# A change to a kernel

A Trainium2 kernel in raw Bass for eight cores. Each change is traced through the code before it is run; then its result is given, and at the end why.

## The inputs

From the reference program:

~~~python
kernel_name = 'mk_recurrent_d1_jaxref_2048_693f77'
~~~

The reference program's inputs, by name, type and shape, before any split over the cores:

~~~text
L0_attn_u: float32 [8, 2048, 2048]
L0_attn_W_in: float32 [10272, 2048]
L0_attn_W_out: float32 [2048, 4096]
L0_ffn_w1: float32 [8192, 2048]
L0_ffn_b1: float32 [8192]
L0_ffn_ln_g: float32 [8192]
L0_ffn_ln_b: float32 [8192]
L0_ffn_w2: float32 [2048, 8192]
L0_ffn_b2: float32 [2048]
~~~

## The kernel

This version passes the check below. Parts that the changes do not touch are left out, as marked.

~~~python
import numpy as np
from contextlib import ExitStack
import concourse.bass as bass
import concourse.mybir as mybir
from concourse.bass_utils import run_bass_kernel_spmd
F32 = mybir.dt.float32
BF16 = mybir.dt.bfloat16
F8 = mybir.dt.float8e4
AF = mybir.ActivationFunctionType
ALU = mybir.AluOpType
AX = mybir.AxisListType
MAGIC = 12582912.0
SC_ATT = 0.08838834764831845
NEG_HALF = -0.5
EPS = 1e-5
T, D, DI = 2048, 2048, 8192
NT, ND = 16, 16
# ... lines 18 to 20 left out
def build_nc():
    nc = bass.Bass("TRN2", target_bir_lowering=False)
    ctx = ExitStack()
    def inp(name, shape, dtype=F32):
        return nc.dram_tensor(name, shape, dtype, kind="ExternalInput").ap()
    def scr(name, shape, dtype):
        return nc.dram_tensor(name, shape, dtype, kind="Internal").ap()
    x_h = inp("x", [T, D])
    wv_h = inp("wv", [128, ND * 1024])
    wkq_h = inp("wkq", [10, 128, ND * 512])
    wout_h = inp("woutT", [4096, D])
    w1_h = inp("w1T", [D, DI])
    w2_h = inp("w2T", [DI, D])
    b1_h = inp("b1", [1, DI])
    g2_h = inp("lng", [1, DI])
    bb2_h = inp("lnb", [1, DI])
    b2_h = inp("b2", [1, D])
    cos_h = inp("cosT", [128, T])
    sin_h = inp("sinT", [128, T])
    tri_h = inp("trimask", [128, 1024])
    id_h = inp("ident", [128, 128])
    y_h = nc.dram_tensor("y", [T, D], F32, kind="ExternalOutput").ap()
    xq1_sc = scr("xq1_sc", [NT, 128, D], BF16)
    q_sc = scr("q_sc", [NKV, 128, NT, 4, 128], BF16)
    at_sc = scr("at_sc", [NT, 128, 4096], BF16)
    s_sc = scr("s_sc", [NT, 128, D], BF16)
    h_sc = scr("h_sc", [NT, 128, DI], F32)
    xq2_sc = scr("xq2_sc", [NT, 128, DI], BF16)
    w1t_sc = scr("w1t_sc", [8, 128, ND * 1024], F8)
# ... lines 50 to 57 stand in the diff
            sems[name] = ctx.enter_context(nc.semaphore(name))
        return sems[name]
    def sb(stack, name, shape, dtype, **kw):
        return stack.enter_context(nc.sbuf_tensor(name, shape, dtype, **kw))
    def pst(stack, name, shape, dtype):
        return stack.enter_context(nc.psum_tensor(name, shape, dtype))
    cpool = sb(ctx, "cpool", [128, 4], F32)
    nc.const_aps.register(F32, SC_ATT, cpool[:, 0:1])
    nc.const_aps.register(F32, NEG_HALF, cpool[:, 1:2])
# ... lines 67 to 72 stand in the diff
    c1c = sb(ctx, "c1c", [128, NT], F32)
    c2i = sb(ctx, "c2i", [128, 32], F32)
# ... lines 75 to 85 stand in the diff
    wv = sb(pa, "wv_sb", [128, ND * 1024], BF16)
    xld = [sb(pa, f"xld{j}", [128, D], F32) for j in range(3)]
# ... lines 88 to 94 stand in the diff
    pTq = [pst(pa, f"pTq{j}", [128, 1024], BF16) for j in range(2)]
    pV = [pst(pa, f"pV{j}", [128, 512], F32) for j in range(4)]
    pa.close()
    k_fm = sb(kv_ctx, "k_fm", [128, NKV * T], BF16, side="right")
    p2 = ExitStack()
# ... lines 100 to 106 stand in the diff
    pPr = [pst(p2, f"pPr{j}", [128, 1024], F32) for j in range(4)]
    p2.close()
    xn_ctx.close()
    p3 = ExitStack()
    qbuf = [sb(p3, f"qbuf{j}", [128, 4096], BF16) for j in range(2)]
    Pp = [sb(p3, f"Pp{j}", [128, 1024], BF16) for j in range(2)]
# ... lines 113 to 120 stand in the diff
    p3.close()
    kv_ctx.close()
    po = ExitStack()
    wob = [sb(po, f"wob{j}", [128, 32 * 512], BF16, side="right")
           for j in range(1)]
    pf = ExitStack()
    xq1b = sb(pf, "xq1b", [128, ND * T], BF16)
    w1b = [sb(pf, f"w1b{j}", [128, ND * 1024], F8) for j in range(2)]
    b1b = [sb(pf, f"b1b{j}", [128, 1024], F32) for j in range(2)]
# ... lines 130 to 137 stand in the diff
    pf.close()
    wob.append(sb(po, "wob1", [128, 32 * 512], BF16, side="right"))
    at = [sb(po, f"at{j}", [128, 4096], BF16) for j in range(3)]
    sst = [sb(po, f"sst{j}", [128, 512], BF16) for j in range(2)]
    gjunk = sb(po, "gjunk", [128, 2048], F8)
    gb2 = [sb(po, f"gb2{j}", [128, 4096], F32) for j in range(2)]
# ... lines 144 to 153 left out
    w2r = sb(pm, "w2r", [128, NOC * D], F8)
    x2q = [sb(pm, f"x2q{j}", [128, NOC * 128], BF16) for j in range(2)]
    b2bc = sb(pm, "b2bc", [128, D], F32)
    mz = [sb(pm, f"mz{j}", [128, D], F32) for j in range(2)]
    xcb = sb(pm, "xcb", [128, D], F32)
    scb = sb(pm, "scb", [128, D], BF16)
# ... lines 160 to 162 left out
        e.drain().then_inc(S("bar"), 1)
        e.wait_ge(S("bar"), 5 * k)
    def A_sync(s):
        def xload(i):
            if i >= 3:
                s.wait_ge(S("a_q"), i - 2)
# ... lines 169 to 195 stand in the diff
        def cols(i):
            b0 = 12 * (i % 2)
            return lambda k: stc[:, b0 + k:b0 + k + 1]
        def stats(i):
            c, bu = cols(i), xld[i % 3]
            v.wait_ge(S(f"a_x{i % 3}"), 16 * (i // 3 + 1))
# ... lines 202 to 208 left out
            v.tensor_scalar_add(c(VEPS), c(VAR), EPS).then_inc(S("a_var"), 1)
        def turned_q(i):
            xq_v = xqst[:].rearrange("p (dc t) -> p dc t", dc=ND)
# ... lines 212 to 221 left out
        for i in range(NT):
            c, bu = cols(i), xld[i % 3]
            v.wait_ge(S("a_inv"), i + 1)
            v.tensor_scalar(bu[:], bu[:], c(MU), c(INV), ALU.subtract,
                            ALU.mult)
# ... lines 227 to 230 left out
            v.tensor_scalar_add(c(M2E), c(M2E), EPS).then_inc(S("a_xn"), 1)
            v.reduce_max(c(MX), bu[:], AX.X, apply_absolute_value=True)
            v.wait_ge(S("a_rst"), i + 1)
            v.drain()
            m1 = m1c[:, i:i + 1]
            v.tensor_mul(m1, c(RST), c(MX))
            v.drain()
            v.tensor_scalar_max(m1, m1, EPS)
# ... lines 239 to 249 left out
            v.tensor_scalar(xqbf[:], bu[:], MAGIC, MAGIC, ALU.add,
                            ALU.subtract).then_inc(S("a_q"), 1)
        turned_q(NT - 1)
        barrier(v, 1)
    def A_act(s):
# ... lines 255 to 257 left out
        xn_v = xn_fm[:].rearrange("p (dc t) -> p dc t", dc=ND)
        def turned_x(i):
            for g in range(2):
                s.wait_ge(S("a_tn"), 2 * i + g + 1)
                s.copy(xn_v[:, g * 8:(g + 1) * 8, i * 128:(i + 1) * 128],
                       pTx[g][:].rearrange("p (j t) -> p j t", j=8)
                       ).then_inc(S("a_en"), 1)
        v_v = v_km[:].rearrange("p (kvh t) -> p kvh t", kvh=NKV)
        def v_out(i):
            for k in range(2):
                s.wait_ge(S("a_vmm"), 2 * i + k + 1)
                s.copy(v_v[:, 4 * k:4 * k + 4, i * 128:(i + 1) * 128],
# ... lines 270 to 281 stand in the diff
            s.activation(c(LNV), c(VEPS), AF.Ln)
            s.drain()
            s.activation(c(INV), c(LNV), AF.Exp,
                         scale=NEG_HALF).then_inc(S("a_inv"), 1)
            s.wait_ge(S("a_xn"), i + 1)
            s.activation(c(LNM), c(M2E), AF.Ln)
            s.drain()
            s.activation(c(RST), c(LNM), AF.Exp,
                         scale=NEG_HALF).then_inc(S("a_rst"), 1)
            if i >= 2:
                s.wait_ge(S("a_tn"), 2 * (i - 1))
            s.copy(xnbf[i % 2][:], bu[:]).then_inc(S("a_bf"), 1)
            s.wait_ge(S("a_qs"), i + 1)
# ... lines 295 to 304 stand in the diff
        for i in range(NT - 4, NT):
            v_out(i)
        barrier(s, 1)
    def A_pe(t):
        def turn_q(i):
            t.wait_ge(S("a_q"), i + 1)
            for g in range(2):
                if i >= 1:
                    t.wait_ge(S("a_eq"), 2 * (i - 1) + g + 1)
                for j in range(8):
                    dc = g * 8 + j
                    ins = t.transpose(pTq[g][:, j * 128:(j + 1) * 128],
                                      xqbf[:, dc * 128:(dc + 1) * 128],
                                      identb[:])
# ... lines 319 to 325 stand in the diff
                if u >= 4:
                    t.wait_ge(S("a_vev"), u - 3)
                for dc in range(ND):
                    ins = t.matmul(pV[u % 4][:],
                                   xn_fm[:, dc * T + i * 128:
                                         dc * T + (i + 1) * 128],
                                   wv[:, dc * 1024 + k * 512:
                                      dc * 1024 + (k + 1) * 512],
                                   start=(dc == 0), stop=(dc == ND - 1))
# ... lines 335 to 346 left out
                ins.then_inc(S("a_tn"), 1)
            if i >= 1:
                turn_q(i - 1)
            if i >= 3:
                proj_v(i - 3)
        turn_q(NT - 1)
# ... lines 353 to 359 stand in the diff
        g.wait_ge(S("a_st"), 16 * NT)
        barrier(g, 1)
# ... lines 362 to 389 stand in the diff
                for nb in range(2):
                    ins = t.matmul(
                        pPr[u % 4][:, nb * 512:(nb + 1) * 512],
                        wpr[b % 2][:, dc * 512 + h * 128:
                                   dc * 512 + (h + 1) * 128],
                        xn_fm[:, dc * T + tb * 1024 + nb * 512:
                              dc * T + tb * 1024 + (nb + 1) * 512],
                        start=(dc == 0), stop=(dc == ND - 1))
            ins.then_inc(S("p_mm"), 1)
        barrier(t, 2)
    def P_vec(v):
        v.wait_ge(S("rope_ld"), 32)
        for u in range(80):
            b, h, tb = u // 8, (u % 8) // 2, u % 2
            ps = pPr[u % 4]
            sl = slice(tb * 1024, (tb + 1) * 1024)
            if b < 2:
                kvh = b * 4 + h
                dst = k_fm[:, kvh * T + tb * 1024:kvh * T + (tb + 1) * 1024]
            else:
                dst = qstg[u % 2][:]
            v.wait_ge(S("p_mm"), u + 1)
            if u >= 18:
                v.wait_ge(S(f"p_st{u % 2}"), 16 * ((u - 16) // 2))
            v.drain()
            v.tensor_mul(a32[:], ps[:], cosT[:, sl])
            v.tensor_mul(b32[0:64, :], ps[64:128, :], ssT[0:64, sl])
            v.tensor_mul(b32[64:128, :], ps[0:64, :], ssT[64:128, sl])
            v.drain()
# ... lines 419 to 426 stand in the diff
                                                     qt=8)
                        ).then_inc(S(f"p_st{u % 2}"), 16)
# ... lines 429 to 574 stand in the diff
            s.dma_start(out=qbuf[qt % 2][:].rearrange("p (kvh f) -> p kvh f",
                                                      kvh=NKV),
# ... lines 577 to 588 stand in the diff
            qb = qbuf[qt % 2]
            if kt == 0 and kvp == 0:
                t.wait_ge(S(f"f_q{qt % 2}"), 16 * (qt // 2 + 1))
            if g >= 2:
                t.wait_ge(S("f_exp"), g - 1)
            for j in range(2):
                kvh = 2 * kvp + j
                ins = t.matmul(pS[g % 2][:, j * 512:(j + 1) * 512],
                               k_fm[:, kvh * T + kt * 128:
                                    kvh * T + (kt + 1) * 128],
                               qb[:, kvh * 512:(kvh + 1) * 512],
                               start=True, stop=True)
            ins.then_inc(S("f_s"), 1)
        def attend(a, kt):
            qt, kvp = blocks[a]
# ... lines 604 to 609 stand in the diff
                t.matmul(pAV[:, j * 512:(j + 1) * 512],
                         v_km[:, (kvh * 16 + kt) * 128:
                              (kvh * 16 + kt + 1) * 128],
                         Pp[g % 2][:, j * 512:(j + 1) * 512],
                         start=(kt == 0), stop=(kt == qt))
            for j in range(2):
                ins = t.matmul(pZ[:, j * 512:(j + 1) * 512], ones_bf[:],
                               Pp[g % 2][:, j * 512:(j + 1) * 512],
                               start=(kt == 0), stop=(kt == qt))
            ins.then_inc(S("f_av"), 1)
        for a, (qt, kvp) in enumerate(blocks):
            for kt in range(qt + 1):
                scores(a, kt)
                if kt >= 1:
                    attend(a, kt - 1)
# ... lines 625 to 630 stand in the diff
            v.tensor_tensor(pS[g % 2][:], pS[g % 2][:], tri2[:],
                            ALU.add).then_inc(S("f_mask"), 1)
            v.wait_ge(S("f_zr"), a + 1)
            if a >= 2:
# ... lines 635 to 643 stand in the diff
                g = step0[a] + kt
                if kt == qt:
                    s.wait_ge(S("f_mask"), a + 1)
                else:
                    s.wait_ge(S("f_s"), g + 1)
                if g >= 2:
                    s.wait_ge(S("f_av"), g - 1)
                s.activation(Pp[g % 2][:], pS[g % 2][:], AF.Exp,
                             scale=SC_ATT).then_inc(S("f_exp"), 1)
            s.wait_ge(S("f_av"), step0[a] + qt + 1)
            s.activation(zl[:], pZ[:], AF.Ln)
            s.drain()
            if a >= 1:
# ... lines 657 to 737 stand in the diff
            v.wait_ge(S(f"w2_st{c % 2}"), 16 * (c // 2))
        v.tensor_single_scalar(tb[:], buf[:], wsc[:, 4:5], ALU.is_lt,
                               saturate=False)
        v.drain()
        v.scalar_tensor_tensor(tb[:], buf[:], wsc[:, 3:4], tb[:], ALU.is_gt,
# ... lines 743 to 749 stand in the diff
        def w1_block(bp):
            if bp >= 2:
                s.wait_ge(S("h_mm"), (bp - 1) * NT)
                s.wait_ge(S("h_ev"), (bp - 1) * NT)
            s.dma_start(out=w1b[bp % 2][:], in_=w1t_sc[bp]
                        ).then_inc(S(f"h_w{bp % 2}"), 16)
            s.dma_start(out=b1b[bp % 2][:],
                        in_=b1_h[0, bp * 1024:(bp + 1) * 1024]
                        .partition_broadcast(128)
                        ).then_inc(S(f"h_b{bp % 2}"), 16)
# ... lines 760 to 762 left out
                        .rearrange("p (qt f) -> p qt f", qt=4),
                        in_=xq1_sc[4 * q:4 * q + 4].rearrange(
                            "qt d f -> d qt f")
                        ).then_inc(S(f"h_x{q}"), 16)
        w1_block(1)
        n = 0
# ... lines 769 to 781 stand in the diff
            bp, qt = u // NT, u % NT
            if qt == 0:
                t.wait_ge(S(f"h_w{bp % 2}"), 16 * (bp // 2 + 1))
            if bp == 0 and qt % 4 == 0:
# ... lines 786 to 791 stand in the diff
                                   xq1b[:, qt * D + dc * 128:
                                        qt * D + (dc + 1) * 128],
                                   w1b[bp % 2][:, dc * 1024 + nb * 512:
                                               dc * 1024 + (nb + 1) * 512],
                                   start=(dc == 0), stop=(dc == ND - 1))
            ins.then_inc(S("h_mm"), 1)
        barrier(t, 4)
    def H_vec(v):
        def stats(b):
            v.wait_ge(S("h_gl"), 4 * (b + 1))
            for i in range(4):
                u = 4 * b + i
                bp, qt = u // NT, u % NT
                for nb in range(2):
                    k = (qt * 16 + bp * 2 + nb) * 6
# ... lines 807 to 810 left out
        for u in range(NUH):
            bp, qt = u // NT, u % NT
            b, i = u // 4, u % 4
            if qt == 0:
                v.wait_ge(S(f"h_b{bp % 2}"), 16 * (bp // 2 + 1))
            if i == 0 and b >= 2:
                v.wait_ge(S(f"h_st{b % 2}"), 16 * (b // 2))
                v.drain()
            v.wait_ge(S("h_mm"), u + 1)
            v.scalar_tensor_tensor(abuf[b % 2][:, i * 1024:(i + 1) * 1024],
                                   pF[u % 4][:], c1c[:, qt:qt + 1],
                                   b1b[bp % 2][:],
# ... lines 823 to 831 stand in the diff
        v.drain()
        for qt in range(NT):
            v.bn_aggr(agg[:, 2 * qt:2 * qt + 2],
                      hst[:, qt * 96:(qt + 1) * 96])
        v.drain()
        ag_v = agg[:].rearrange("p (qt k) -> p k qt", k=2)
        v.tensor_copy(mv[:, 0:16], ag_v[:, 0, :])
        v.tensor_scalar_add(mv[:, 16:32], ag_v[:, 1, :],
                            EPS).then_inc(S("h_var"), 1)
        while c < 64:
# ... lines 842 to 844 left out
    def H_act(s):
        c = 0
        for b in range(NBAT):
            ab = abuf[b % 2]
            for i in range(4):
                s.wait_ge(S("h_ev"), 4 * b + i + 1)
                s.activation(ab[:, i * 1024:(i + 1) * 1024],
                             ab[:, i * 1024:(i + 1) * 1024], AF.Silu)
            s.drain()
            for i in range(4):
# ... lines 855 to 864 stand in the diff
        s.activation(mv[:, 16:32], mv[:, 16:32], AF.Exp,
                     scale=NEG_HALF).then_inc(S("h_inv"), 1)
        barrier(s, 4)
    def H_pool(g):
        g.dma_start(out=wob[0][:].rearrange("p (h o) -> p h o", h=32),
                    in_=wout_h[:, 0:512].rearrange("(h p) o -> p h o", p=128)
                    ).then_inc(S("o_w0"), 16)
        def h_store(b):
            bp, qg = b // 4, b % 4
            g.wait_ge(S("h_gl"), 4 * (b + 1))
            g.dma_start(out=h_sc[4 * qg:4 * qg + 4, :,
                                 bp * 1024:(bp + 1) * 1024].rearrange(
                                     "q p o -> p q o"),
                        in_=abuf[b % 2][:].rearrange("p (q o) -> p q o", q=4)
# ... lines 879 to 891 stand in the diff
            c += 1
        for j in range(2):
            g.wait_ge(S(f"h_st{j}"), 16 * (NBAT // 2))
            g.wait_ge(S(f"w2_st{j}"), 16 * 32)
        g.wait_ge(S("h_inv"), 1)
        g.dma_start(out=mv_sc[:, :], in_=mv[:]).then_inc(S("h_mv"), 16)
        g.wait_ge(S("h_mv"), 16)
        barrier(g, 4)
    NS = 32
# ... lines 901 to 907 left out
    def O_load(s, u):
        s.dma_start(out=at[u % 3][:], in_=at_sc[u % NT]
                    ).then_inc(S(f"o_a{u % 3}"), 16)
    def G_sync(s):
# ... lines 912 to 919 left out
        for j, row in enumerate((g2_h, bb2_h)):
# ... lines 921 to 924 left out
        for k in range(1, NS):
            G_load(s, k)
        barrier(s, 5)
    def G_pe(t):
# ... lines 929 to 954 left out
        for k in range(NS - 3, NS):
# ... lines 956 to 958 left out
    def G_vec(v):
# ... lines 960 to 962 left out
        def affine(k):
            a, qt, th = ga[k % 3], k // 2, k % 2
            v.wait_ge(S(f"g_h{k % 3}"), 16 * (k // 3 + 1))
            v.scalar_tensor_tensor(a[:], a[:],
                                   mv2[:, th * 32 + qt:th * 32 + qt + 1],
                                   gb2[0][:], ALU.subtract, ALU.mult)
            v.drain()
            v.scalar_tensor_tensor(a[:], a[:],
                                   mv2[:, th * 32 + 16 + qt:
                                       th * 32 + 17 + qt],
                                   gb2[1][:], ALU.mult, ALU.add
                                   ).then_inc(S("g_y"), 1)
        def peak(k):
            v.drain()
            v.reduce_max(sc(k, 1), ga[k % 3][:], AX.X,
                         apply_absolute_value=True)
        def fold(k):
# ... lines 980 to 982 left out
            v.tensor_tensor(sc(k, 0), sc(k, 0), gs2[:, k % 2:k % 2 + 1],
                            ALU.add)
# ... lines 985 to 987 left out
            v.tensor_tensor(gst[:, b0 + 4:b0 + 5], sc(k, 0), sc(k, 2),
                            ALU.add)
            v.tensor_tensor(sc(k, 5), sc(k, 1), sc(k, 3), ALU.max)
            v.drain()
            v.tensor_scalar(sc(k, 4), sc(k, 4), 1.0 / DI, EPS, ALU.mult,
                            ALU.add).then_inc(S("g_ex"), 1)
        def scales(k):
            v.wait_ge(S("g_rst"), k + 1)
            v.tensor_scalar(sc(k, 5), sc(k, 5), sc(k, 6), EPS, ALU.mult,
# ... lines 997 to 999 left out
            v.tensor_scalar(c2i[:, cc:cc + 1], sc(k, 5), wsc[:, 5:6],
                            1.0 / 127.0, ALU.mult, ALU.mult)
            v.reciprocal(sc(k, 5), sc(k, 5))
            v.drain()
            v.tensor_scalar(sc(k, 7), sc(k, 6), sc(k, 5), 127.0, ALU.mult,
                            ALU.mult).then_inc(S("g_qs"), 1)
        def level(k):
# ... lines 1007 to 1009 left out
            v.tensor_single_scalar(gxq[k % 2][:], ga[k % 3][:], MAGIC,
                                   ALU.subtract).then_inc(S("g_xq"), 1)
# ... lines 1012 to 1015 left out
        for k in range(NS):
# ... lines 1017 to 1024 left out
        fold(NS - 1)
        level(NS - 2)
        scales(NS - 1)
        level(NS - 1)
        barrier(v, 5)
    def G_act(s):
# ... lines 1031 to 1033 left out
        def o_out(u):
# ... lines 1035 to 1037 left out
            s.copy(sst[u % 2][:], pO[u % 4][:]).then_inc(S("o_ev"), 1)
            if u + 3 < 64:
                O_load(s, u + 3)
        def turned(k):
# ... lines 1042 to 1044 left out
            for g in range(4):
                s.wait_ge(S("g_tr"), 4 * k + g + 1)
                s.copy(x2_v[:, :, :, 8 * g:8 * g + 8],
                       pT[g][:].rearrange("p (j t h) -> p t h j", j=8, h=2)
                       ).then_inc(S("g_te"), 1)
        def square(k):
# ... lines 1051 to 1054 left out
            s.activation(gjunk[:], ga[k % 3][:, 0:2048], AF.Square, saturate=False,
                         accum_out=sc(k, 0))
            s.drain()
            s.activation(gjunk[:], ga[k % 3][:, 2048:4096], AF.Square, saturate=False,
                         accum_out=gs2[:, k % 2:k % 2 + 1]
# ... lines 1060 to 1072 left out
        for k in range(NS):
# ... lines 1074 to 1086 left out
        rsq(NS - 1)
        shift(NS - 1)
        while u < 64:
            o_out(u)
            u += 1
        for k in range(NS - 3, NS):
            turned(k)
        barrier(s, 5)
    def G_pool(g):
# ... lines 1096 to 1107 left out
        def q_store(k):
            g.wait_ge(S("g_te"), 4 * (k + 1))
            g.dma_start(out=xq2_sc[k // 2, :, (k % 2) * 4096:
                                   (k % 2 + 1) * 4096],
                        in_=x2st[k % 2][:]).then_inc(S(f"g_st{k % 2}"), 16)
# ... lines 1113 to 1129 stand in the diff
        g.wait_ge(S("g_c2"), 16)
        for j in range(2):
            g.wait_ge(S(f"g_st{j}"), 16 * 16)
        for j in range(2):
            g.wait_ge(S(f"o_st{j}"), 16 * 32)
# ... lines 1135 to 1149 left out
        for qt in range(2, NT):
            acts(qt)
    def M_pe(t):
        for qt in range(NT):
# ... lines 1154 to 1157 left out
            for oc in range(NOC):
                if qt == 0 and oc % 4 == 0:
                    t.wait_ge(S(f"m_w{oc // 4}"), 16)
                for db in range(4):
                    ins = t.matmul(pM[2 * (qt % 2) + db // 2][
                                       :, (db % 2) * 512:(db % 2 + 1) * 512],
                                   x2_v[:, oc],
                                   w2r[:, oc * D + db * 512:
                                       oc * D + (db + 1) * 512],
# ... lines 1167 to 1169 left out
    def M_vec(v):
        v.wait_ge(S("m_c2"), 32)
        v.wait_ge(S("m_b2"), 16)
        for qt in range(NT):
# ... lines 1174 to 1176 left out
            for k in range(2):
                v.wait_ge(S("m_mm"), 2 * qt + k + 1)
                v.scalar_tensor_tensor(z[:, k * 1024:(k + 1) * 1024],
# ... lines 1180 to 1182 left out
                                       ALU.mult, ALU.add
# ... lines 1184 to 1191 left out
        for qt in range(NT):
# ... lines 1193 to 1203 left out
        for qt in range(NT):
# ... lines 1205 to 1260 left out
    ctx.close()
    return nc
def _rope_tables():
# ... lines 1264 to 1269 left out
    cos = np.cos(emb).astype(np.float32).T.copy()
    sin = np.sin(emb).astype(np.float32).T.copy()
    ss = sin.copy()
    ss[0:64] = -sin[0:64]
    return np.ascontiguousarray(cos), np.ascontiguousarray(ss)
def kernel(L0_attn_u, L0_attn_W_in, L0_attn_W_out, L0_ffn_w1, L0_ffn_b1,
# ... lines 1276 to 1278 left out
    wv = np.ascontiguousarray(
        w_in[4096:5120].reshape(1024, ND, 128).transpose(2, 1, 0)
        .reshape(128, ND * 1024))
    wkq = np.ascontiguousarray(
        w_in[5120:10240].reshape(10, 512, ND, 128).transpose(0, 3, 2, 1)
        .reshape(10, 128, ND * 512))
# ... lines 1285 to 1288 left out
    b1 = np.asarray(L0_ffn_b1, dtype=np.float32).reshape(1, DI)
    lng = np.asarray(L0_ffn_ln_g, dtype=np.float32).reshape(1, DI)
    lnb = np.asarray(L0_ffn_ln_b, dtype=np.float32).reshape(1, DI)
    b2 = np.asarray(L0_ffn_b2, dtype=np.float32).reshape(1, D)
# ... lines 1293 to 1299 left out
    for i in range(nb):
        in_maps.append(dict(
            x=np.ascontiguousarray(np.asarray(L0_attn_u[i],
                                              dtype=np.float32)),
            wv=wv, wkq=wkq, woutT=woutT, w1T=w1T, w2T=w2T, b1=b1, lng=lng,
# ... lines 1305 to 1310 left out
~~~

## The check

Each version is built for the chip and then run in the instruction-level simulator with its race detector on. The run must end, and the outputs must be finite and agree with the reference within bounds. A version can fail by a data race, a semaphore race, a deadlock, NaN or inf, wrong values, a read of memory that it has not written, or a refusal by the build. The simulator fills memory that was never written with NaN and refuses most reads of bytes that still belong to an earlier tile.

## Change 1, to the kernel above

~~~diff
--- before.py
+++ after.py
@@ -50,8 +50,6 @@
     w2t_sc = scr("w2t_sc", [128, NOC, D], F8)
     mv_sc = scr("mv_sc", [128, 32], F32)
     c2_sc = scr("c2_sc", [128, 32], F32)
-    wfold_sc = scr("wfold_sc", [2, 32], F32)
-    wrep_sc = scr("wrep_sc", [2, 128, 3], F32)
     sems = {}
     def S(name):
         if name not in sems:
@@ -67,6 +65,7 @@
     nc.const_aps.register(F32, -1.0, cpool[:, 2:3])
     nc.const_aps.register(F32, MAGIC, cpool[:, 3:4])
     ones_bf = sb(ctx, "ones_bf", [128, 128], BF16)
+    ones_f = sb(ctx, "ones_f", [128, 128], F32)
     identb = sb(ctx, "identb", [128, 128], BF16)
     identf = sb(ctx, "identf", [128, 128], F32)
     m1c = sb(ctx, "m1c", [128, NT], F32)
@@ -75,11 +74,11 @@
     c2c = sb(ctx, "c2c", [128, NT], F32)
     mv = sb(ctx, "mv", [128, 32], F32)
     wsc = sb(ctx, "wsc", [128, 8], F32)
-    srow = sb(ctx, "srow_w", [1, 96], F32)
     wacc = sb(ctx, "wacc", [128, 8], F32)
+    w1part = sb(ctx, "w1part", [128, 64], F32)
+    w2part = sb(ctx, "w2part", [128, 64], F32)
     kv_ctx = ExitStack()
     v_km = sb(kv_ctx, "v_km", [128, NKV * T], BF16, side="right")
-    tri2 = sb(kv_ctx, "tri2", [128, 1024], F32, side="right")
     xn_ctx = ExitStack()
     xn_fm = sb(xn_ctx, "xn_fm", [128, ND * T], BF16)
     pa = ExitStack()
@@ -88,7 +87,7 @@
     xnbf = [sb(pa, f"xnbf{j}", [128, D], BF16) for j in range(2)]
     xqbf = sb(pa, "xqbf", [128, D], BF16)
     xqst = sb(pa, "xqst", [128, D], BF16)
-    wstg = [sb(pa, f"wstg{j}", [128, 1024], F32) for j in range(2)]
+    w1a = [sb(pa, f"w1a{j}", [128, 2048], F32) for j in range(2)]
     bnst = sb(pa, "bnst", [128, 24], F32)
     stc = sb(pa, "stc", [128, 2 * 12], F32)
     pTx = [pst(pa, f"pTx{j}", [128, 1024], BF16) for j in range(2)]
@@ -100,7 +99,7 @@
     wpr = [sb(p2, f"wpr{j}", [128, ND * 512], BF16) for j in range(2)]
     cosT = sb(p2, "cosT_sb", [128, T], F32)
     ssT = sb(p2, "ssT_sb", [128, T], F32)
-    wst2 = [sb(p2, f"wst2{j}", [128, 1024], F32) for j in range(3)]
+    w1p = [sb(p2, f"w1p{j}", [128, 2048], F32) for j in range(2)]
     a32 = sb(p2, "a32", [128, 1024], F32)
     b32 = sb(p2, "b32", [128, 1024], F32)
     qstg = [sb(p2, f"qstg{j}", [128, 1024], BF16) for j in range(2)]
@@ -113,8 +112,9 @@
     zl = sb(p3, "zl", [128, 1024], F32)
     zr = sb(p3, "zr", [128, 1024], F32)
     atile = [sb(p3, f"atile{j}", [128, 1024], BF16) for j in range(2)]
-    wch1 = [sb(p3, f"wch1_{j}", [128, DI], F32) for j in range(2)]
-    tern1 = [sb(p3, f"tern1_{j}", [128, DI], F8) for j in range(2)]
+    tri2 = sb(p3, "tri2", [128, 1024], F32)
+    wch1 = [sb(p3, f"wch1_{j}", [128, 4096], F32) for j in range(2)]
+    tern1 = [sb(p3, f"tern1_{j}", [128, 4096], F8) for j in range(2)]
     pS = [pst(p3, f"pS{j}", [128, 1024], F32) for j in range(2)]
     pAV = pst(p3, "pAV", [128, 1024], F32)
     pZ = pst(p3, "pZ", [128, 1024], F32)
@@ -130,8 +130,6 @@
     abuf = [sb(pf, f"abuf{j}", [128, 4096], F32) for j in range(2)]
     wch2 = [sb(pf, f"wch2_{j}", [128, D], F32) for j in range(2)]
     tern2 = [sb(pf, f"tern2_{j}", [128, D], F8) for j in range(2)]
-    wjunk = sb(pf, "wjunk", [128, D], BF16)
-    wpart = sb(pf, "wpart", [128, 64], F32)
     hst = sb(pf, "hst", [128, NT * 96], F32)
     agg = sb(pf, "agg", [128, 2 * NT], F32)
     pF = [pst(pf, f"pF{j}", [128, 1024], F32) for j in range(4)]
@@ -169,27 +167,20 @@
             s.dma_start(out=xld[i % 3][:],
                         in_=x_h[i * 128:(i + 1) * 128, :]
                         ).then_inc(S(f"a_x{i % 3}"), 16)
-        def wload(n):
-            if n >= 2:
-                s.wait_ge(S("a_cast"), n - 1)
-            s.dma_start(out=wstg[n % 2][:],
-                        in_=wv_h[:, n * 1024:(n + 1) * 1024]
-                        ).then_inc(S(f"a_w{n % 2}"), 16)
         xload(0)
         s.dma_start(out=identf[:], in_=id_h[:, :]).then_inc(S("ident_ld"), 16)
         xload(1)
-        wload(0)
-        wload(1)
         xload(2)
-        for n in range(2, ND):
-            wload(n)
-        s.dma_start(out=tri2[:], in_=tri_h[:, :]).then_inc(S("const_ld"), 16)
         for i in range(3, NT):
             xload(i)
-        s.wait_ge(S("const_ld"), 16)
+            for n in range(2 * (i - 3), 2 * (i - 2)):
+                if n >= 2:
+                    s.wait_ge(S("w1_sum"), n - 1)
+                w1_piece(s, w1a[n % 2], n)
         barrier(s, 1)
     def A_vec(v):
         v.memset(ones_bf[:], 1.0)
+        v.memset(ones_f[:], 1.0)
         v.memset(cpool[:, 0:1], SC_ATT)
         v.memset(cpool[:, 2:3], -1.0)
         v.memset(cpool[:, 1:2], NEG_HALF).then_inc(S("const_v"), 1)
@@ -270,12 +261,7 @@
                        pV[(2 * i + k) % 4][:].rearrange("p (j t) -> p j t",
                                                         j=4)
                        ).then_inc(S("a_vev"), 1)
-        def cast(n):
-            s.wait_ge(S(f"a_w{n % 2}"), 16 * (n // 2 + 1))
-            s.copy(wv[:, n * 1024:(n + 1) * 1024], wstg[n % 2][:]
-                   ).then_inc(S("a_cast"), 1)
         s.wait_ge(S("const_v"), 1)
-        n = 0
         for i in range(NT):
             c, bu = cols(i), xld[i % 3]
             s.wait_ge(S("a_var"), i + 1)
@@ -295,10 +281,9 @@
             s.mul(bu[:], bu[:], c(QS)).then_inc(S("a_tqs"), 1)
             if i >= 1:
                 turned_x(i - 1)
-            for k in range(6):
-                if n < ND:
-                    cast(n)
-                    n += 1
+            if i >= 3:
+                for n in range(2 * (i - 3), 2 * (i - 2)):
+                    w1_sum(s, w1a[n % 2], n)
             if i >= 4:
                 v_out(i - 4)
         turned_x(NT - 1)
@@ -319,7 +304,8 @@
                 ins.then_inc(S("a_tq"), 1)
         def proj_v(i):
             if i == 0:
-                t.wait_ge(S("a_cast"), ND)
+                for n in range(4):
+                    t.wait_ge(S(f"a_w{n}"), 16)
             t.wait_ge(S("a_en"), 2 * (i + 1))
             for k in range(2):
                 u = 2 * i + k
@@ -353,7 +339,21 @@
         for i in range(NT - 3, NT):
             proj_v(i)
         barrier(t, 1)
+    def w1_piece(s, buf, n):
+        c, k = n // 4, n % 4
+        src = (w1_h[c * 128:(c + 1) * 128, k * 2048:(k + 1) * 2048]
+               if n < 64 else w2_h[(n - 64) * 128:(n - 63) * 128, :])
+        s.dma_start(out=buf[:], in_=src).then_inc(S(f"w1_in{n % 2}"), 16)
+    def w1_sum(s, buf, n):
+        s.wait_ge(S(f"w1_in{n % 2}"), 16 * (n // 2 + 1))
+        s.activation(buf[:], buf[:], AF.Abs,
+                     accum_out=(w1part if n < 64 else w2part)[
+                         :, n % 64:n % 64 + 1]).then_inc(S("w1_sum"), 1)
     def A_pool(g):
+        for n in range(4):
+            g.dma_start(out=wv[:, n * 4096:(n + 1) * 4096],
+                        in_=wv_h[:, n * 4096:(n + 1) * 4096]
+                        ).then_inc(S(f"a_w{n}"), 16)
         for i in range(NT):
             g.wait_ge(S("a_eq"), 2 * (i + 1))
             g.dma_start(out=xq1_sc[i], in_=xqst[:]).then_inc(S("a_st"), 16)
@@ -362,28 +362,20 @@
     def P_sync(s):
         s.dma_start(out=cosT[:], in_=cos_h[:, :]).then_inc(S("rope_ld"), 16)
         s.dma_start(out=ssT[:], in_=sin_h[:, :]).then_inc(S("rope_ld"), 16)
-        for n in range(80):
-            b, k = n // 8, n % 8
-            if n >= 3:
-                s.wait_ge(S("p_cast"), n - 2)
-            s.dma_start(out=wst2[n % 3][:],
-                        in_=wkq_h[b, :, k * 1024:(k + 1) * 1024]
-                        ).then_inc(S(f"p_w{n % 3}"), 16)
+        for n in range(26, 128):
+            if n >= 28:
+                s.wait_ge(S("w1_sum"), n - 1)
+            w1_piece(s, w1p[n % 2], n)
         barrier(s, 2)
     def P_act(s):
-        for n in range(80):
-            b, k = n // 8, n % 8
-            s.wait_ge(S(f"p_w{n % 3}"), 16 * (n // 3 + 1))
-            if b >= 2:
-                s.wait_ge(S("p_mm"), 8 * (b - 1))
-            s.copy(wpr[b % 2][:, k * 1024:(k + 1) * 1024], wst2[n % 3][:]
-                   ).then_inc(S("p_cast"), 1)
+        for n in range(26, 128):
+            w1_sum(s, w1p[n % 2], n)
         barrier(s, 2)
     def P_pe(t):
         for u in range(80):
             b, h, tb = u // 8, (u % 8) // 2, u % 2
             if u % 8 == 0:
-                t.wait_ge(S("p_cast"), 8 * (b + 1))
+                t.wait_ge(S(f"p_w{b % 2}"), 16 * (b // 2 + 1))
             if u >= 4:
                 t.wait_ge(S("p_rope"), u - 3)
             for dc in range(ND):
@@ -419,8 +411,18 @@
             v.tensor_add(dst, a32[:], b32[:]).then_inc(S("p_rope"), 1)
         barrier(v, 2)
     def P_pool(g):
+        def wkq_block(b):
+            if b >= 2:
+                g.wait_ge(S("p_mm"), 8 * (b - 1))
+            g.dma_start(out=wpr[b % 2][:], in_=wkq_h[b]
+                        ).then_inc(S(f"p_w{b % 2}"), 16)
+        wkq_block(0)
+        wkq_block(1)
+        wkq_block(2)
         for u in range(16, 80):
             b, h, tb = u // 8, (u % 8) // 2, u % 2
+            if u % 8 == 0 and b + 1 < 10:
+                wkq_block(b + 1)
             g.wait_ge(S("p_rope"), u + 1)
             g.dma_start(out=q_sc[b - 2, :, tb * 8:(tb + 1) * 8, h, :],
                         in_=qstg[u % 2][:].rearrange("p (qt t) -> p qt t",
@@ -429,146 +431,30 @@
         for j in range(2):
             g.wait_ge(S(f"p_st{j}"), 16 * 32)
         barrier(g, 2)
-    WN = (16,)
-    WF = (DI,)
-    WELEM = (D * DI,)
-    W_H = (w1_h,)
-    WCH = (wch1,)
-    WTN = (tern1,)
-    def w_load(s, wi, n):
-        nch, F = WN[wi], WF[wi]
-        c = n % nch
-        if n >= 2:
-            s.wait_ge(S(f"w{wi}_used"), n - 1)
-        s.dma_start(out=WCH[wi][n % 2][:, 0:F],
-                    in_=W_H[wi][c * 128:(c + 1) * 128, :]
-                    ).then_inc(S(f"w{wi}_ld{n % 2}"), 16)
-    def w_stat(v, wi, c):
-        F = WF[wi]
-        if c == 0:
-            v.memset(wacc[:, wi:wi + 1], 0.0)
-        v.wait_ge(S(f"w{wi}_ld{c % 2}"), 16 * (c // 2 + 1))
+    def w_scale(v, wi, tot, elems):
+        v.tensor_scalar(wacc[:, 4:5], tot, 1.0 / elems, EPS, ALU.mult,
+                        ALU.max)
         v.drain()
-        v.tensor_reduce(wacc[:, 2 + wi:3 + wi], WCH[wi][c % 2][:, 0:F], AX.X,
-                        ALU.add, apply_absolute_value=True)
+        v.tensor_scalar_mul(wsc[:, 3 * wi:3 * wi + 1], wacc[:, 4:5], 0.5)
+        v.tensor_scalar_mul(wsc[:, 3 * wi + 1:3 * wi + 2], wacc[:, 4:5], -0.5)
+        v.tensor_scalar_mul(wsc[:, 3 * wi + 2:3 * wi + 3], wacc[:, 4:5], 1.0)
         v.drain()
-        v.tensor_add(wacc[:, wi:wi + 1], wacc[:, wi:wi + 1],
-                     wacc[:, 2 + wi:3 + wi]).then_inc(S(f"w{wi}_used"), 1)
-    def w_scales_vec(v, wi):
-        col, SB = 4 + 2 * wi, 48 * wi
-        r = srow[0:1, :]
-        v.drain()
-        v.tensor_copy(wacc[:, col:col + 1],
-                      wacc[:, wi:wi + 1]).then_inc(S(f"w{wi}_fold"), 1)
-        for k, h in enumerate((64, 32)):
-            v.wait_ge(S(f"w{wi}_half"), 16 * (k + 1))
-            v.drain()
-            v.tensor_tensor(wacc[0:h, col:col + 1], wacc[0:h, col:col + 1],
-                            wacc[0:h, col + 1:col + 2],
-                            ALU.add).then_inc(S(f"w{wi}_fold"), 1)
-        v.wait_ge(S(f"w{wi}_row"), 32)
-        v.drain()
-        v.reduce_sum(r[:, SB + 32:SB + 33], r[:, SB:SB + 32], AX.X)
-        v.drain()
-        v.tensor_scalar_mul(r[:, SB + 33:SB + 34], r[:, SB + 32:SB + 33],
-                            1.0 / WELEM[wi])
-        v.drain()
-        v.tensor_scalar_max(r[:, SB + 36:SB + 37], r[:, SB + 33:SB + 34], EPS)
-        v.drain()
-        v.tensor_scalar_mul(r[:, SB + 34:SB + 35], r[:, SB + 36:SB + 37], 0.5)
-        v.tensor_scalar_mul(r[:, SB + 35:SB + 36], r[:, SB + 36:SB + 37],
-                            -0.5)
-        v.drain().then_inc(S(f"w{wi}_fold"), 1)
-        v.wait_ge(S(f"w{wi}_rep"), 16 * 9)
-        if wi == 0:
-            v.tensor_scalar(c1c[:], m1c[:], wsc[:, 2:3], 1.0 / 127.0,
-                            ALU.mult, ALU.mult)
-    def w_scales_pool(g, wi):
-        col, SB = 4 + 2 * wi, 48 * wi
-        for k, h in enumerate((64, 32)):
-            g.wait_ge(S(f"w{wi}_fold"), k + 1)
-            g.dma_start(out=wacc[0:h, col + 1:col + 2],
-                        in_=wacc[h:2 * h, col:col + 1]
-                        ).then_inc(S(f"w{wi}_half"), 16)
-        g.wait_ge(S(f"w{wi}_fold"), 3)
-        g.dma_start(out=wfold_sc[wi, :], in_=wacc[0:32, col:col + 1]
-                    ).then_inc(S(f"w{wi}_row"), 16)
-        g.wait_ge(S(f"w{wi}_row"), 16)
-        g.dma_start(out=srow[0:1, SB:SB + 32], in_=wfold_sc[wi, :]
-                    ).then_inc(S(f"w{wi}_row"), 16)
-        g.wait_ge(S(f"w{wi}_fold"), 4)
-        g.dma_start(out=wrep_sc[wi, 0:1, :], in_=srow[0:1, SB + 34:SB + 37]
-                    ).then_inc(S(f"w{wi}_rep"), 16)
-        for k in range(7):
-            n = 1 << k
-            g.wait_ge(S(f"w{wi}_rep"), 16 * (k + 1))
-            g.dma_start(out=wrep_sc[wi, n:2 * n, :], in_=wrep_sc[wi, 0:n, :]
-                        ).then_inc(S(f"w{wi}_rep"), 16)
-        g.wait_ge(S(f"w{wi}_rep"), 16 * 8)
-        g.dma_start(out=wsc[:, 3 * wi:3 * wi + 3], in_=wrep_sc[wi, :, :]
-                    ).then_inc(S(f"w{wi}_rep"), 16)
-    def w_tern(v, wi, c):
-        nch, F = WN[wi], WF[wi]
-        n = nch + c
-        buf, tb = WCH[wi][n % 2], WTN[wi][c % 2]
-        v.wait_ge(S(f"w{wi}_ld{n % 2}"), 16 * (n // 2 + 1))
-        if c >= 2:
-            v.wait_ge(S(f"w{wi}_st{c % 2}"), 16 * (c // 2))
-        v.drain()
-        v.tensor_single_scalar(tb[:, 0:F], buf[:, 0:F],
-                               wsc[:, 3 * wi + 1:3 * wi + 2], ALU.is_lt,
-                               saturate=False)
-        v.drain()
-        v.scalar_tensor_tensor(tb[:, 0:F], buf[:, 0:F],
-                               wsc[:, 3 * wi:3 * wi + 1], tb[:, 0:F],
-                               ALU.is_gt, ALU.subtract,
-                               saturate=False).then_inc(S(f"w{wi}_used"), 1)
-    def w_store(g, wi, c):
-        nch, F = WN[wi], WF[wi]
-        tb = WTN[wi][c % 2]
-        g.wait_ge(S(f"w{wi}_used"), nch + c + 1)
-        g.dma_start(out=w1t_sc[:, :, c * 1024:(c + 1) * 1024].rearrange(
-                        "ob d o -> d ob o"),
-                    in_=tb[:, 0:F].rearrange("d (ob o) -> d ob o", ob=8)
-                    ).then_inc(S(f"w{wi}_st{c % 2}"), 16)
-    def w_steps(wi):
-        return 2 * WN[wi] + 1
-    def w_sync(s, wi, k):
-        nch = WN[wi]
-        if k == 0:
-            w_load(s, wi, 0)
-            w_load(s, wi, 1)
-        elif k < nch - 1:
-            w_load(s, wi, k + 1)
-        elif k == nch:
-            w_load(s, wi, nch)
-            w_load(s, wi, nch + 1)
-        elif nch < k < 2 * nch - 1:
-            w_load(s, wi, k + 1)
-    def w_vec(v, wi, k):
-        nch = WN[wi]
-        if k < nch:
-            w_stat(v, wi, k)
-        elif k == nch:
-            w_scales_vec(v, wi)
-        else:
-            w_tern(v, wi, k - nch - 1)
-    def w_pool(g, wi, k):
-        nch = WN[wi]
-        if k == nch:
-            w_scales_pool(g, wi)
-        elif k > nch:
-            w_store(g, wi, k - nch - 1)
-    def w_pool_end(g, wi):
-        for j in range(2):
-            g.wait_ge(S(f"w{wi}_st{j}"), 16 * (WN[wi] // 2))
     blocks = [(qt, kvp) for qt in range(NT) for kvp in range(4)]
     step0 = {}
     n_steps = 0
     for a, (qt, kvp) in enumerate(blocks):
         step0[a] = n_steps
         n_steps += qt + 1
+    def w1_load(s, n):
+        c, hf = n // 2, n % 2
+        if n >= 2:
+            s.wait_ge(S("w1_tern"), n - 1)
+        s.dma_start(out=wch1[n % 2][:],
+                    in_=w1_h[c * 128:(c + 1) * 128,
+                             hf * 4096:(hf + 1) * 4096]
+                    ).then_inc(S(f"w1_ld{n % 2}"), 16)
     def F_sync(s):
+        s.dma_start(out=tri2[:], in_=tri_h[:, :]).then_inc(S("const_ld"), 16)
         for qt in range(NT):
             if qt >= 2:
                 s.wait_ge(S("f_s"), step0[4 * (qt - 2) + 3] + qt - 2 + 1)
@@ -577,12 +463,13 @@
                         in_=q_sc[:, :, qt, :, :].rearrange(
                             "kvh hd g t -> hd kvh (g t)")
                         ).then_inc(S(f"f_q{qt % 2}"), 16)
-            for kvp in range(4):
-                k = qt * 4 + kvp
-                if k < w_steps(0):
-                    w_sync(s, 0, k)
+            for n in range(2 * qt, 2 * qt + 2):
+                w1_load(s, n)
         barrier(s, 3)
     def F_pe(t):
+        t.wait_ge(S("w1_red"), 1)
+        t.matmul(pAV[:, 0:1], ones_f[:], wacc[:, 0:1], start=True, stop=True
+                 ).then_inc(S("w1_tot"), 1)
         def scores(a, kt):
             qt, kvp = blocks[a]
             g = step0[a] + kt
@@ -604,6 +491,8 @@
             g = step0[a] + kt
             if kt == 0 and a >= 1:
                 t.wait_ge(S("f_at"), a)
+            if kt == 0 and a == 0:
+                t.wait_ge(S("w1_sc"), 1)
             t.wait_ge(S("f_exp"), g + 1)
             for j in range(2):
                 kvh = 2 * kvp + j
@@ -625,6 +514,12 @@
             attend(a, qt)
         barrier(t, 3)
     def F_vec(v):
+        v.reduce_sum(wacc[:, 0:1], w1part[:], AX.X).then_inc(S("w1_red"), 1)
+        v.wait_ge(S("w1_tot"), 1)
+        w_scale(v, 0, pAV[:, 0:1], D * DI)
+        v.tensor_scalar(c1c[:], m1c[:], wsc[:, 2:3], 1.0 / 127.0,
+                        ALU.mult, ALU.mult).then_inc(S("w1_sc"), 1)
+        v.wait_ge(S("const_ld"), 16)
         for a, (qt, kvp) in enumerate(blocks):
             g = step0[a] + qt
             v.wait_ge(S("f_s"), g + 1)
@@ -635,9 +530,11 @@
                 v.wait_ge(S(f"f_st{a % 2}"), 16 * (a // 2))
             v.tensor_tensor(atile[a % 2][:], pAV[:], zr[:],
                             ALU.mult).then_inc(S("f_at"), 1)
-            if a < w_steps(0):
-                w_vec(v, 0, a)
         barrier(v, 3)
+    def at_store(s, a):
+        qt, kvp = blocks[a]
+        s.dma_start(out=at_sc[qt, :, kvp * 1024:(kvp + 1) * 1024],
+                    in_=atile[a % 2][:]).then_inc(S(f"f_st{a % 2}"), 16)
     def F_act(s):
         for a, (qt, kvp) in enumerate(blocks):
             for kt in range(qt + 1):
@@ -657,81 +554,47 @@
                 s.wait_ge(S("f_at"), a)
             s.activation(zr[:], zl[:], AF.Exp,
                          scale=-1.0).then_inc(S("f_zr"), 1)
+            if a >= 1:
+                at_store(s, a - 1)
+        s.wait_ge(S("f_at"), 64)
+        at_store(s, 63)
+        for j in range(2):
+            s.wait_ge(S(f"f_st{j}"), 16 * 32)
         barrier(s, 3)
     def F_pool(g):
-        for a, (qt, kvp) in enumerate(blocks):
-            g.wait_ge(S("f_at"), a + 1)
-            g.dma_start(out=at_sc[qt, :, kvp * 1024:(kvp + 1) * 1024],
-                        in_=atile[a % 2][:]).then_inc(S(f"f_st{a % 2}"), 16)
-            if a < w_steps(0):
-                w_pool(g, 0, a)
+        g.wait_ge(S("w1_sc"), 1)
+        for n in range(32):
+            c, hf = n // 2, n % 2
+            buf, tb = wch1[n % 2], tern1[n % 2]
+            g.wait_ge(S(f"w1_ld{n % 2}"), 16 * (n // 2 + 1))
+            if n >= 2:
+                g.wait_ge(S(f"w1_st{n % 2}"), 16 * (n // 2))
+            g.tensor_single_scalar(tb[:], buf[:], wsc[:, 1:2], ALU.is_lt,
+                                   saturate=False)
+            g.drain()
+            g.scalar_tensor_tensor(tb[:], buf[:], wsc[:, 0:1], tb[:],
+                                   ALU.is_gt, ALU.subtract,
+                                   saturate=False).then_inc(S("w1_tern"), 1)
+            g.wait_ge(S("w1_tern"), n + 1)
+            g.dma_start(out=w1t_sc[4 * hf:4 * hf + 4, :,
+                                   c * 1024:(c + 1) * 1024].rearrange(
+                                       "ob d o -> d ob o"),
+                        in_=tb[:].rearrange("d (ob o) -> d ob o", ob=4)
+                        ).then_inc(S(f"w1_st{n % 2}"), 16)
         for j in range(2):
-            g.wait_ge(S(f"f_st{j}"), 16 * 32)
-        w_pool_end(g, 0)
+            g.wait_ge(S(f"w1_st{j}"), 16 * 16)
         barrier(g, 3)
     NBP = 8
     NUH = NBP * NT
     NBAT = NUH // 4
-    TERN_U = 58
+    TERN_U = 4
     def w2_load(s, n):
-        c = n % 64
         if n >= 2:
             s.wait_ge(S("w2_used"), n - 1)
-        s.dma_start(out=wch2[n % 2][:], in_=w2_h[c * 128:(c + 1) * 128, :]
+        s.dma_start(out=wch2[n % 2][:], in_=w2_h[n * 128:(n + 1) * 128, :]
                     ).then_inc(S(f"w2_ld{n % 2}"), 16)
-    def w2_sum(s, c):
-        s.wait_ge(S(f"w2_ld{c % 2}"), 16 * (c // 2 + 1))
-        s.drain()
-        s.activation(wjunk[:], wch2[c % 2][:], AF.Abs,
-                     accum_out=wpart[:, c:c + 1]).then_inc(S("w2_used"), 1)
-    def w2_scale_step(v, k):
-        r = srow[0:1, :]
-        if k == 0:
-            v.wait_ge(S("w2_used"), 64)
-            v.reduce_sum(wacc[:, 6:7], wpart[:], AX.X).then_inc(S("w2_fold"), 1)
-        elif k <= 2:
-            h = 64 if k == 1 else 32
-            v.wait_ge(S("w2_half"), 16 * k)
-            v.drain()
-            v.tensor_tensor(wacc[0:h, 6:7], wacc[0:h, 6:7], wacc[0:h, 7:8],
-                            ALU.add).then_inc(S("w2_fold"), 1)
-        elif k == 3:
-            v.wait_ge(S("w2_row"), 32)
-            v.drain()
-            v.reduce_sum(r[:, 80:81], r[:, 48:80], AX.X)
-            v.drain()
-            v.tensor_scalar(r[:, 84:85], r[:, 80:81], 1.0 / (DI * D), EPS,
-                            ALU.mult, ALU.max)
-            v.drain()
-            v.tensor_scalar_mul(r[:, 82:83], r[:, 84:85], 0.5)
-            v.tensor_scalar_mul(r[:, 83:84], r[:, 84:85], -0.5)
-            v.drain().then_inc(S("w2_fold"), 1)
-        else:
-            v.wait_ge(S("w2_rep"), 16 * 9)
-    def w2_scale_pool(g):
-        for k, h in enumerate((64, 32)):
-            g.wait_ge(S("w2_fold"), k + 1)
-            g.dma_start(out=wacc[0:h, 7:8], in_=wacc[h:2 * h, 6:7]
-                        ).then_inc(S("w2_half"), 16)
-        g.wait_ge(S("w2_fold"), 3)
-        g.dma_start(out=wfold_sc[1, :], in_=wacc[0:32, 6:7]
-                    ).then_inc(S("w2_row"), 16)
-        g.wait_ge(S("w2_row"), 16)
-        g.dma_start(out=srow[0:1, 48:80], in_=wfold_sc[1, :]
-                    ).then_inc(S("w2_row"), 16)
-        g.wait_ge(S("w2_fold"), 4)
-        g.dma_start(out=wrep_sc[1, 0:1, :], in_=srow[0:1, 82:85]
-                    ).then_inc(S("w2_rep"), 16)
-        for k in range(7):
-            n = 1 << k
-            g.wait_ge(S("w2_rep"), 16 * (k + 1))
-            g.dma_start(out=wrep_sc[1, n:2 * n, :], in_=wrep_sc[1, 0:n, :]
-                        ).then_inc(S("w2_rep"), 16)
-        g.wait_ge(S("w2_rep"), 16 * 8)
-        g.dma_start(out=wsc[:, 3:6], in_=wrep_sc[1, :, :]
-                    ).then_inc(S("w2_rep"), 16)
     def w2_tern(v, c):
-        n = 64 + c
+        n = c
         buf, tb = wch2[n % 2], tern2[c % 2]
         v.wait_ge(S(f"w2_ld{n % 2}"), 16 * (n // 2 + 1))
         if c >= 2:
@@ -743,7 +606,7 @@
                                ALU.subtract,
                                saturate=False).then_inc(S("w2_used"), 1)
     def w2_store(g, c):
-        g.wait_ge(S("w2_used"), 64 + c + 1)
+        g.wait_ge(S("w2_used"), c + 1)
         g.dma_start(out=w2t_sc[:, c, :], in_=tern2[c % 2][:]
                     ).then_inc(S(f"w2_st{c % 2}"), 16)
     def H_sync(s):
@@ -769,13 +632,10 @@
         for bp in range(NBP):
             if bp >= 2:
                 w1_block(bp)
-            for k in range(16):
-                if n < 128:
+            for k in range(10):
+                if n < 64:
                     w2_load(s, n)
                     n += 1
-        while n < 128:
-            w2_load(s, n)
-            n += 1
         barrier(s, 4)
     def H_pe(t):
         for u in range(NUH):
@@ -786,6 +646,11 @@
                 t.wait_ge(S(f"h_x{qt // 4}"), 16)
             if u >= 4:
                 t.wait_ge(S("h_ev"), u - 3)
+            if u == TERN_U:
+                t.wait_ge(S("w2_red"), 1)
+                t.matmul(pF[u % 4][:, 0:1], ones_f[:], wacc[:, 6:7],
+                         start=True, stop=True).then_inc(S("w2_tot"), 1)
+                t.wait_ge(S("w2_sc"), 1)
             for dc in range(ND):
                 for nb in range(2):
                     ins = t.matmul(pF[u % 4][:, nb * 512:(nb + 1) * 512],
@@ -823,9 +688,14 @@
                                    ALU.mult, ALU.add).then_inc(S("h_ev"), 1)
             if i == 3 and b >= 1:
                 stats(b - 1)
-            if TERN_U - 5 <= u < TERN_U:
-                w2_scale_step(v, u - TERN_U + 5)
-            if u >= TERN_U and c < 64:
+            if u == TERN_U - 2:
+                v.reduce_sum(wacc[:, 6:7], w2part[:], AX.X
+                             ).then_inc(S("w2_red"), 1)
+            if u == TERN_U - 1:
+                v.wait_ge(S("w2_tot"), 1)
+                w_scale(v, 1, pF[TERN_U % 4][:, 0:1], D * DI)
+                v.drain().then_inc(S("w2_sc"), 1)
+            if u >= TERN_U and u % 2 == 0 and c < 64:
                 w2_tern(v, c)
                 c += 1
         stats(NBAT - 1)
@@ -855,10 +725,6 @@
                 s.activation(ab[:, i * 1024:(i + 1) * 1024],
                              ab[:, i * 1024:(i + 1) * 1024],
                              AF.Gelu).then_inc(S("h_gl"), 1)
-            for k in range(5):
-                if c < 64:
-                    w2_sum(s, c)
-                    c += 1
         s.wait_ge(S("h_var"), 1)
         s.activation(mv[:, 16:32], mv[:, 16:32], AF.Ln)
         s.drain()
@@ -879,13 +745,11 @@
                         ).then_inc(S(f"h_st{b % 2}"), 16)
         c = 0
         for u in range(NUH):
-            if u >= TERN_U and c < 64:
+            if u >= TERN_U and u % 2 == 0 and c < 64:
                 w2_store(g, c)
                 c += 1
             if u % 4 == 1 and u >= 5:
                 h_store(u // 4 - 1)
-            if u == TERN_U - 5:
-                w2_scale_pool(g)
         h_store(NBAT - 1)
         while c < 64:
             w2_store(g, c)
@@ -1113,17 +977,17 @@
         wout_block(1)
         u = 0
         for k in range(NS):
+            if k >= 3:
+                q_store(k - 3)
             while u < 64 and u < 2 * k + 1:
                 s_store(u)
                 u += 1
                 if u == 18 or u == 34:
                     wout_block(2 + (u - 18) // 16)
-            if k >= 4:
-                q_store(k - 4)
         while u < 64:
             s_store(u)
             u += 1
-        for k in range(NS - 4, NS):
+        for k in range(NS - 3, NS):
             q_store(k)
         g.wait_ge(S("g_qs"), NS)
         g.dma_start(out=c2_sc[:, :], in_=c2i[:]).then_inc(S("g_c2"), 16)
~~~

### Trace

**Step 1. Hunks in order.**
- The DRAM scratches `wfold_sc` and `wrep_sc` go.
- `ones_f`, `w1part` and `w2part` come; `srow` goes; `tri2` moves into `p3`.
- `wstg` becomes `w1a`, `wst2` becomes `w1p`, and `wch1`/`tern1` are halved. `wjunk` and `wpart` go.
- A_sync: `wload` goes and `w1_piece` 0..25 come. A_act: `cast` is replaced by `w1_sum`. A_pe waits `a_w0..3`. A_pool loads `wv` with a cast.
- P: pieces 26..127 go through sync and act, and `wkq_block` moves to pool.
- F: the `w1` total comes from a matmul into `pAV[:, 0:1]`. The ternary step moves to pool and the `atile` stores move to act.
- H: `TERN_U = 4`, the `w2` total goes through `pF[0]`, ternary steps run on even `u` only, and sync makes 10 `w2_load` calls per `bp`.
- G_pool: `q_store` is reordered.

**Step 2. Space in P.** Persistent tensors: cpool 16, ones_bf 256, ones_f 512, identb 256, identf 512, m1c 64, c1c 64, c2i 128, c2c 64, mv 128, wsc 32, wacc 32, w1part 256, w2part 256, in all 2576. Adding v_km 32768, xn_fm 65536, k_fm 32768, wpr 32768, cos and sin 16384, w1p 16384, a32 and b32 8192, qstg 4096 gives 211472. The Trainium skill's SBUF page gives about 208 KiB usable, so about 1,300 bytes remain. The old layout came to 210832. It fits.

**Step 3. Phase A pieces.** At sync `i` = 3, pieces 0 and 1 go out with no wait. At `i` = 4, pieces 2 and 3 wait `w1_sum` >= 1 and 2, which act's iteration 3 supplies. At `i` = 15, pieces 24 and 25 wait 23 and 24, and act's iteration 14 has brought the count to 24. Act's iteration `i` needs `xload(i)`, which sync issues before the pieces of the same trip. No cycle arises. Each parity's `w1_in` has one DMA in flight, since `w1_sum` >= n-1 means piece n-2 was consumed.

**Step 4. `wv` by pool.** F32 to BF16 needs a casting DMA, which the skill's DMA page ties to GpSimd; the issuer is `g`. Four pieces of 4096 columns cover 16384, and `proj_v(0)` waits on all four semaphores. Every printed `a_cast` wait left with its increments.

**Step 5. Phase P.** Pieces 26 and 27 start after barrier 1. Piece 26 waits `w1_in0` >= 16*14 on the act side; 13 even pieces came before it. Pool: block 2 waits `p_mm` >= 8, block 3 at `u` = 16 waits 16, block 9 at `u` = 64 waits 64. Units up to 16 need no store, and unit 24 needs block 3, already issued. Could block 4's wait for `p_mm` >= 24 starve P_vec of stores? Pool has issued stores 16..23 by then, so it does not.

**Step 6. Phase F total.** `reduce_sum` raises `w1_red`, PE writes `pAV[:, 0:1]`, vector reads it after `w1_tot`, and the first `attend` waits `w1_sc` before touching `pAV`. Meanwhile `scores` writes only the `pS` banks. `w_scale` drains between dependent operations, and pool reads `wsc` only after `w1_sc`. `tri2` is read after `const_ld`.

**Step 7. Phase F pool and act.** Pool operands are all in SBUF; no PSUM is touched. The Trainium skill does not say whether GpSimd takes this `scalar_tensor_tensor` form, so some build risk remains. Load 2 waits `w1_tern` >= 1, and once past `w1_sc` pool depends only on loads and its own work, so these waits do not hold sync for ever. `at_store(a - 1)` follows `s.wait_ge(S("f_at"), a)`. Vector at `a` = 2 needs store 0, issued in act's trip 1. This holds.

**Step 8. Phase H total.** PE at `u` = 4 waits `h_ev` >= 1, then `w2_red`, raised at vector's `u` = 2. Vector at `u` = 3 needs `h_mm` >= 4, already given, then `w2_tot`, and raises `w2_sc`. `pF[0]` was emptied at unit 0. No cycle here.

**Step 9. Phase H: sync loads against ternary steps.** `w2_used` is now raised only by `w2_tern`, once per call. The vector line is `if u >= TERN_U and u % 2 == 0 and c < 64`, so tern `c` runs at `u` = 4 + 2c. Sync runs
`if bp >= 2: w1_block(bp)` and then `for k in range(10)` with `w2_load`, which waits `w2_used` >= n-1.

For `bp` = 0, loads 0..9 go out; load 9 waits 8, reached by tern 7 at `u` = 18. For `bp` = 1, loads 10..19 must go out before `w1_block(2)`. Load 15 waits 14: tern 13, at `u` = 30. Load 16 waits 15: tern 14, at `u` = 32.

Can vector reach `u` = 32 without `w1_block(2)`? It waits `h_mm` >= 33, so PE must finish unit 32. There `bp` = 2 and `qt` = 0, and PE executes `t.wait_ge(S(f"h_w{bp % 2}"), 16 * (bp // 2 + 1))`, that is `h_w0` >= 32. Only block 0 has raised `h_w0`, to 16. The other 16 comes from `w1_block(2)`, which stands behind loads 16..19 on sync's queue.

The cycle is closed: sync at load 16 waits for tern 14, tern 14 waits for unit 32 on vector, unit 32 waits for `w1_block(2)`, and that waits for sync. Vector's trips to `u` = 31 can raise `w2_used` only to 14.

**Step 10. Could another increment break it?** The old `w2_sum` on act raised `w2_used` by 5 per batch, 20 per `bp`, ahead of 16 loads. It is removed, and now 8 terns per `bp` face 10 loads. The tail `while c < 64` lies after vector's loop. Block 1 raises `h_w1`, not `h_w0`. Nothing helps.

**Step 11. G_pool.** `q_store(k - 3)` now precedes the `s_store` calls, and the tail covers 29..31, so all 32 are stored. G's other lines are largely left out; the run would not get there.

**Step 12. Weighing.** The cycle in step 9 holds on every schedule, because it is made of program order and counts. Phases A, P and F close on the printed lines, with GpSimd's acceptance of the ternary operations the only earlier doubt. The forecast is that the run will stop in phase H with sync, PE, vector and those behind them waiting for ever.

Verdict before the run: it deadlocks (chance of passing: 3 in 100).

### Result

The version was refused by the build.

~~~text
ValueError: I-28362: Engine Pool is invalid for TensorScalarPtr instruction. Must be DVE. A scalar_tensor_tensor runs only on the Vector engine (DVE), and the compiler refuses the program. Use nc.vector.scalar_tensor_tensor
  line 1162, in kernel: nc = build_nc()
  line 1117, in build_nc: @block.gpsimd
  line 1121, in _: F_pool(g)
  line 575, in F_pool: g.scalar_tensor_tensor(tb[:], buf[:], wsc[:, 0:1], tb[:],
~~~

## Trying a fix

The build refuses line 575 in F_pool: instruction I-28362, the `g.scalar_tensor_tensor`, is emitted as TensorScalarPtr on engine Pool, and the message allows this operation only on DVE. Change 1 moved the w1 ternary step from Vector to `g`; step 7 only doubted this call. The repair issues it on Vector, as the kernel did before, and both comparisons go into F_vec; tern n runs in even block a = 2n, and Pool keeps the stores. Step 9's cycle is mended too: only 8*bp - 2 w2 terns precede unit 16*bp, and load n waits for n - 1. Ahead of `w1_block(bp)` at most 8*bp loads fit, so `range(10)` must be `range(8)`, giving 64 in all.

~~~diff
--- before.py
+++ after.py
@@ -531,4 +531,18 @@
             v.tensor_tensor(atile[a % 2][:], pAV[:], zr[:],
                             ALU.mult).then_inc(S("f_at"), 1)
+            if a % 2 == 0:
+                n = a // 2
+                buf, tb = wch1[n % 2], tern1[n % 2]
+                v.wait_ge(S(f"w1_ld{n % 2}"), 16 * (n // 2 + 1))
+                if n >= 2:
+                    v.wait_ge(S(f"w1_st{n % 2}"), 16 * (n // 2))
+                v.drain()
+                v.tensor_single_scalar(tb[:], buf[:], wsc[:, 1:2], ALU.is_lt,
+                                       saturate=False)
+                v.drain()
+                v.scalar_tensor_tensor(tb[:], buf[:], wsc[:, 0:1], tb[:],
+                                       ALU.is_gt, ALU.subtract,
+                                       saturate=False
+                                       ).then_inc(S("w1_tern"), 1)
         barrier(v, 3)
     def at_store(s, a):
@@ -563,17 +577,7 @@
         barrier(s, 3)
     def F_pool(g):
-        g.wait_ge(S("w1_sc"), 1)
         for n in range(32):
             c, hf = n // 2, n % 2
-            buf, tb = wch1[n % 2], tern1[n % 2]
-            g.wait_ge(S(f"w1_ld{n % 2}"), 16 * (n // 2 + 1))
-            if n >= 2:
-                g.wait_ge(S(f"w1_st{n % 2}"), 16 * (n // 2))
-            g.tensor_single_scalar(tb[:], buf[:], wsc[:, 1:2], ALU.is_lt,
-                                   saturate=False)
-            g.drain()
-            g.scalar_tensor_tensor(tb[:], buf[:], wsc[:, 0:1], tb[:],
-                                   ALU.is_gt, ALU.subtract,
-                                   saturate=False).then_inc(S("w1_tern"), 1)
+            tb = tern1[n % 2]
             g.wait_ge(S("w1_tern"), n + 1)
             g.dma_start(out=w1t_sc[4 * hf:4 * hf + 4, :,
@@ -633,5 +637,5 @@
             if bp >= 2:
                 w1_block(bp)
-            for k in range(10):
+            for k in range(8):
                 if n < 64:
                     w2_load(s, n)
~~~

Vector ran both comparisons before the change, so the refusal should go. Load 2*qt + 1 waits for tern 2*qt - 1, made at block 4*qt - 2, before block 4*qt + 4 needs the next `qbuf` load, so phase F closes. In phase H load 15 waits for 14 terns, the last at u = 30, before `w1_block(2)` is needed. No space is added. The main risk left is G_pool, where `q_store(k - 3)` now precedes the stores and G_act is mostly unseen. Chance of passing: 77 in 100.

The patched version passed the check.

The run confirms that the build accepts `v.scalar_tensor_tensor` here and that the whole patched program finishes with right values, though the patched version was not run on a chip. The patch cures the fault for the check. It gives up moving the w1 ternary step to Pool, and also puts the `ALU.is_lt` comparison, which was not the refused line, back on Vector. `range(8)` was never run alone.

## Why change 1 failed

The engine handle alone decides the refusal: a `scalar_tensor_tensor` belongs to the Vector engine, whatever its shapes, dtypes and waits. The rule comes from the build's message. Before the change the removed `w_tern` issued it on `v`.

The second fault has its own rule: a load that waits on a consumer's count may not stand in one queue ahead of a load which that consumer needs before it can reach that count. The refusal hid this one, so the hang itself was counted, not run.

On a chip. The build refuses this version, so no program exists and nothing reaches a chip.

The trace in hindsight. Step 7 met the deciding line and left only "some build risk", and step 12 ranked the phase H cycle above it, although a build refusal comes before any run. The verdict was right that the version fails and wrong about how. The printed code gave a hint: the removed `w_tern` and every other printed `scalar_tensor_tensor` stand on `v`, so this was the first on Pool. The Trainium skill's page on VectorE names the instruction among Vector ones, though it lists `tensor_tensor` there too, which GpSimd also runs, so the list alone does not rule Pool out.

The step 9 cycle survives a recount: load 16 waits `w2_used` >= 15, terns up to `u` = 30 give 14, and unit 32 needs `w1_block(2)` behind that load. The patched version lacks it: eight loads in each `bp` put load 15 last before `w1_block(2)`, and it waits only for 14. The run does not show the cycle by itself, since both mends went in together.

To carry over. When a change moves an instruction to another engine's queue, check that instruction's legality on the new engine first: a `scalar_tensor_tensor` belongs on Vector only. A build refusal comes before any deadlock found later in the trace, and it can hide that deadlock, so mend both.
